# A change to a kernel

A Trainium2 kernel in raw Bass. Each change is traced through the code before it is run; then its result is given, and at the end why.

## The inputs

From the reference program:

~~~python
kernel_name = 'mk_seq_postln_d2_jaxref_r8_4bdee6'
~~~

The reference program's inputs, by name, type and shape:

~~~text
L0_attn_x: float32 [8, 256, 256]
L0_attn_Wq: float32 [16, 128, 256]
L0_attn_Wk: float32 [16, 128, 256]
L0_attn_Wv: float32 [16, 128, 256]
L0_ffn_router_w: float32 [256, 16]
L0_ffn_router_b: float32 [16]
L0_ffn_expert_w: float32 [256, 256]
L0_ffn_expert_b: float32 [256]
L1_attn_W: float32 [512, 256]
L1_attn_b: float32 [512]
L1_ffn_rms_weight: float32 [256]
L1_ffn_router_w: float32 [256, 8]
L1_ffn_w_gate: float32 [8, 256, 128]
L1_ffn_w_up: float32 [8, 256, 128]
L1_ffn_w_down: float32 [8, 128, 256]
L1_ffn_sw_gate: float32 [256, 128]
L1_ffn_sw_up: float32 [256, 128]
L1_ffn_sw_down: float32 [128, 256]
~~~

## The kernel

This version passes the check below. Parts that the changes do not touch are left out, as marked.

~~~python
from contextlib import ExitStack
import concourse.bass as bass
from concourse import mybir
F32 = mybir.dt.float32
BF16 = mybir.dt.bfloat16
I32 = mybir.dt.int32
F32R = mybir.dt.float32r
ACT = mybir.ActivationFunctionType
ALU = mybir.AluOpType
AX = mybir.AxisListType
P = 128
NB, T, C = 8, 256, 256
TT = T // P
NT = NB * TT
HC = 128
NH, HD = 16, 8
# ... lines 17 to 34 left out
ROWS = 27
N_LATER = 6
FILL_SLOTS = (9, 10)
Q_LATE = 1
VB = 4
LAG = 3
VW = 32
NEG = -1.0e30
SCALE = float(HD) ** -0.5
# ... lines 44 to 50 stand in the diff
Q = 4
QT = NT // Q
QN = QT * P
ON_DVE = 3
BEGIN = (0, 1, 3, 5)
FIRST_EXPERT = 13
MISC = 14
def program(nc, x_in, Wq, Wk, Wv, r0_w, r0_b, e0_w, e0_b, W1, b1, rms_w, r1_w, w_gate, w_up, w_down,
            sw_gate, sw_up, sw_down, out):
    with ExitStack() as whole:
        def keep(name, shape, dt=F32):
            return whole.enter_context(nc.sbuf_tensor(name, shape, dt))
        m = Kept()
        m.x = keep("x", [P, NT, C])
        m.y0 = keep("y0", [P, NT, C])
        m.sg = keep("sg", [P, NT, E0])
        m.ident = keep("ident", [P, P])
        m.half_neg = keep("half_neg", [P, NT])
# ... lines 69 to 74 stand in the diff
        m.b1 = keep("b1s", [P, 4])
        m.rms = keep("rms", [P, 2])
        m.r1w = keep("r1w", [P, 2, E1])
        m.r1_hi = keep("r1_hi", [P, 2, E1])
        m.r1_lo = keep("r1_lo", [P, 2, E1])
        m.w_lo = keep("w_lo", [P, 3, E1 + 1, 2, FF])
        m.w_hi = keep("w_hi", [P, 3, E1 + 1, 2, FF])
# ... lines 82 to 87 stand in the diff
    pass
def attention(nc, m, x_in, Wq, Wk, Wv, r0_w, r0_b, e0_w, e0_b, W1, b1, rms_w, r1_w, w_gate, w_up, w_down,
              sw_gate, sw_up, sw_down):
    with ExitStack() as ctx:
        x, sg, ident, half_neg, y0 = m.x, m.sg, m.ident, m.half_neg, m.y0
        def sb(name, shape, dt=F32):
            return ctx.enter_context(nc.sbuf_tensor(name, shape, dt))
        def psum(name, shape, dt=F32):
            return ctx.enter_context(nc.psum_tensor(name, shape, dt))
        def sem(name):
            return ctx.enter_context(nc.semaphore(name))
        def at_least(eng, s, n):
            if n > 0:
                eng.wait_ge(s, n)
# ... lines 102 to 106 left out
        in_T = sb("in_T", [P, 2, T])
        xT = sb("xT", [P, 2, 2, T])
# ... lines 109 to 111 left out
        kT = sb("kT", [P, 2, PAIRS, T], BF16)
        qT = sb("qT", [P, 2, 2, PAIRS, T], BF16)
# ... lines 114 to 117 left out
        nmT = sb("nmT", [2 * 3 * PAIRS, T], BF16)
        probs = sb("probs", [P, 2, 6, 512])
        oT = sb("oT", [P, 2, 2, 2, T])
# ... lines 121 to 135 left out
        ld_x = [sem(f"ld_x{b}") for b in range(NB)]
# ... lines 137 to 141 left out
        a_ps, a_max = sem("a_ps"), sem("a_max")
        nm_tok, nmT_ps, nmT_sb, nm_rows = sem("nm_tok"), sem("nmT_ps"), sem("nmT_sb"), sem("nm_rows")
        b_ps, b_exp, b_cut, pv_ps, o_sb = sem("b_ps"), sem("b_exp"), sem("b_cut"), sem("pv_ps"), sem("o_sb")
        ot_ps = sem("ot_ps")
        ln_mv, ln_rs, ln_x = sem("ln_mv"), sem("ln_rs"), sem("ln_x")
        xT_ps, xT_sb = sem("xT_ps"), sem("xT_sb")
        lg_ps, lg_in, lg_sub, lg_exp, s_tok = sem("lg_ps"), sem("lg_in"), sem("lg_sub"), sem("lg_exp"), sem("s_tok")
        o_div, added, filled = sem("o_div"), sem("added"), sem("filled")
        v_fixed, q_zero = sem("v_fixed"), sem("q_zero")
# ... lines 151 to 156 stand in the diff
            return [0 <= s + ahead[n] < NB for n in range(MISC)]
        NMT, QKV0, QKV1, FILL2, FILL3, XT, LG, OT0, OT1, Y0, Y1, FILL0, FILL1, INT = range(MISC)
        ahead = {NMT: -1, QKV0: 1, QKV1: 1, FILL2: 0, FILL3: 0, XT: -3, LG: -3, OT0: -2, OT1: -2, Y0: -3, Y1: -3,
                 FILL0: 1, FILL1: 1, INT: 2}
        fills = [FILL0, FILL1, FILL2, FILL3]
        emptied = {NMT: (nmT_sb, 1, 1), OT0: (o_div, 2, 1), OT1: (o_div, 2, 2), INT: (inT_sb, 1, 1),
                   QKV0: (part_r, 2, 1), QKV1: (part_r, 2, 2), XT: (xT_sb, 1, 1),
                   LG: (lg_in, 1, 1), FILL0: (q_sb, 8, 2), FILL1: (q_sb, 8, 4),
# ... lines 165 to 177 left out
        def _(sp):
            sp.dma_start(x[:, 0:TT, :], x_in[0].rearrange("(n p) c -> p n c", p=P)).then_inc(ld_x[0], 16)
            for i, w in enumerate((Wq, Wk, Wv)):
# ... lines 181 to 183 left out
            for b in range(1, NB):
# ... lines 185 to 191 left out
            for dst, src in later:
                sp.dma_start(dst, src, allow_slow_non_contiguous=True).then_inc(ld_later, 16)
            def expert_in(e):
                if e >= 2:
                    sp.wait_ge(wlo_ok, 3 * (e - 1))
                gate, up, down = (sw_gate, sw_up, sw_down) if e == 0 else (w_gate[e - 1], w_up[e - 1], w_down[e - 1])
                sp.dma_start(w_in[:, e % 2, 0], gate.rearrange("(k p) f -> p k f", p=P)).then_inc(ld_e[e], 16)
                sp.dma_start(w_in[:, e % 2, 1], up.rearrange("(k p) f -> p k f", p=P)).then_inc(ld_e[e], 16)
                sp.dma_start(w_in[:, e % 2, 2], down.rearrange("f (k d) -> f k d", k=2)).then_inc(ld_e[e], 16)
            expert_in(0)
            for b in range(NB):
# ... lines 203 to 208 left out
            sp.wait_ge(ld_later, 16 * N_LATER)
# ... lines 210 to 212 left out
        def _(pool):
# ... lines 214 to 221 left out
            pool.affine_select(out=causal[:, :, :], in_=causal[:, :, :], compare_op=ALU.is_ge, fill=NEG, base=0,
                               pattern=[[0, 4], [-1, P]], channel_multiplier=1).then_inc(consts, 1)
            beside = vaug[:, :, :, :, HD:].rearrange("p b t h d -> p (b t h) d")
            pool.memset(beside, 0.0).then_inc(v_fixed, 1)
            pool.wait_ge(v_fixed, 1)
            pool.memset(beside[:, :, 0:1], 1.0).then_inc(v_fixed, 1)
            for par in range(2):
                other = slice(64 - 64 * par, P - 64 * par)
                pool.wait_ge(*((v_fixed, 2) if par == 0 else (q_zero, 1)))
# ... lines 231 to 236 stand in the diff
                pool.affine_select(out=m.same[:, 0, :], in_=m.same[:, 0, :], compare_op=ALU.not_equal, fill=1.0,
                                   base=-E0 * c, pattern=[[-1, E0]], channel_multiplier=1).then_inc(masks, 1)
            pool.wait_ge(masks, NB + 1)
            pool.tensor_copy(m.same[:, 1:, :], m.same[:, 0:1, :].to_broadcast([P, NB - 1, E0])).then_inc(masks, 1)
            pool.wait_ge(masks, NB + 2)
            pool.affine_select(out=m.before[:, :, :], in_=m.same[:, :, :], compare_op=ALU.is_gt, fill=0.0, base=0,
                               pattern=[[E0, NB], [0, E0]], channel_multiplier=-1).then_inc(masks, 1)
            def cut(b, u, lo, hi):
                pool.wait_ge(b_exp, 12 * b + 6 * u + hi)
                w = P if lo == 0 else T
                part = probs[:, u, lo:hi, :].rearrange("p c (h t) -> p (c h) t", t=w)[:, :, 0:P]
                pool.affine_select(out=part, in_=part, compare_op=ALU.is_ge, fill=0.0, base=0,
                                   pattern=[[0, 8], [1, P]], channel_multiplier=-1).then_inc(b_cut, 1)
            def add_attn(b):
                for t in range(TT):
                    pool.wait_ge(o_div, TT * b + t + 1)
                    xv = x[:, TT * b + t, 0:HC].rearrange("p (r a d) -> p a r d", a=2, d=HD)
                    pool.tensor_tensor(xv, xv, attn[:, t, :, :, :], ALU.add).then_inc(added, 1)
            def scales(b):
                pool.wait_ge(ln_mv, b + 1)
                at_least(pool, ln_x, TT * b)
                pool.tensor_tensor(rstd[:, :], mv[:, :, 1], half_neg[:, 0:TT], ALU.pow).then_inc(ln_rs, 1)
                pool.wait_ge(ln_rs, 2 * b + 1)
                pool.tensor_tensor(shift[:, :], mv[:, :, 0], rstd[:, :], ALU.mult).then_inc(ln_rs, 1)
            def weights_low(r):
                pool.wait_ge(whi_ok, r + 1)
                pool.tensor_tensor(weight_row(m.w_lo, r).bitcast(F32R), raw_row(r), weight_row(m.w_hi, r), ALU.subtract
                                   ).then_inc(wlo_ok, 1)
            def add_bias(b):
                pool.wait_ge(y0_sb, TT * (b + 1))
                yv = y0[:, TT * b:TT * (b + 1), :]
                pool.tensor_tensor(yv, yv, m.e0b[:, :].unsqueeze(1).to_broadcast([P, TT, C]), ALU.add
                                   ).then_inc(y0_ok, 1)
            for s in range(-2, NB + 3):
                cur, prev = 0 <= s - 1 < NB, 0 <= s - 2 < NB
                if 0 <= s - 3 < NB:
# ... lines 273 to 279 left out
                    add_attn(s - 2)
                if cur:
                    cut(s - 1, 1, 0, 2)
                for r in rows_of(s):
                    weights_low(r)
                if s == NB:
                    pool.wait_ge(r1_ok, 1)
                    pool.tensor_tensor(m.r1_lo[:, :, :].bitcast(F32R), m.r1w[:, :, :], m.r1_hi[:, :, :], ALU.subtract
# ... lines 288 to 293 stand in the diff
        N_CONST = 3
        @block.scalar
        def _(act):
            act.wait_ge(wT_ps, 1)
            act.copy(wT[:, :], misc[0][:, 0:3 * P]).then_inc(wT_sb, 1)
            def nmT_out(b):
                act.wait_ge(nmT_ps, b + 1)
                at_least(act, nm_rows, 32 * b)
                act.copy(nmT[:, :], misc[NMT % 2][:, :].bitcast(BF16)[0:48, 0:T]).then_inc(nmT_sb, 1)
            def inT_out(b):
                act.wait_ge(inT_ps, b + 1)
                act.copy(in_T[:, b % 2, :], misc[INT % 2][:, 0:T]).then_inc(inT_sb, 1)
            def qkv_out(b, t):
# ... lines 307 to 313 left out
                act.copy(vaug[:, b % VB, t, :, 0:HD],
# ... lines 315 to 317 left out
                act.copy(stacks[:, b % 2, :, t, :, 0:HD],
                         bank[:, 0:2 * P].rearrange("p (a h d) -> p a h d", a=2, d=HD)).then_inc(part_a, 1)
            def exps(b, k):
# ... lines 321 to 323 left out
                if k % 6 == 0:
                    at_least(act, pv_ps, 2 * b + u - 1)
                act.activation(probs[:, u, k % 6, :], bbank[n % 3][:, :], ACT.Exp, scale=SCALE).then_inc(b_exp, 1)
            def o_out(b, u):
                act.wait_ge(pv_ps, 2 * b + u + 1)
                if u == 0:
                    at_least(act, ot_ps, TT * (b - 1))
                act.copy(oT[:, b % 2, u, :, :], obank[:, :].rearrange("p (a t) -> p a t", a=2)).then_inc(o_sb, 1)
            def xT_out(b):
                act.wait_ge(xT_ps, b + 1)
                at_least(act, y0_ps, TT * (b - 1))
                act.copy(xT[:, b % 2, :, :],
                         misc[XT % 2][:, :].rearrange("p (k t) -> p k t", k=2)).then_inc(xT_sb, 1)
            def y0_out(b, t):
                act.wait_ge(y0_ps, TT * b + t + 1)
                act.copy(y0[:, TT * b + t, :], misc[(Y0 + t) % 2][:, 0:C]).then_inc(y0_sb, 1)
            def weights_high(r):
                if r % 3 == 0:
                    act.wait_ge(ld_e[r // 3], 48)
                act.copy(weight_row(m.w_hi, r).bitcast(F32R), raw_row(r)).then_inc(whi_ok, 1)
            def fill_out(b, f):
# ... lines 345 to 347 left out
                act.copy(kT[:, b % 2, 2 * f:2 * f + 2, :], fill_view(b, f)[:, 1]).then_inc(k_sb, 1)
            def normalise(b):
                act.wait_ge(ln_rs, 2 * b + 2)
                for t in range(TT):
                    xv = x[:, TT * b + t, :]
                    act.activation(xv, xv, ACT.Identity, bias=shift[:, t:t + 1], scale=rstd[:, t:t + 1]
# ... lines 354 to 357 left out
            for s in range(-2, NB + 3):
                def has(n):
                    return uses(s)[n]
                for k in range(12):
# ... lines 362 to 372 left out
                    if k in FILL_SLOTS and has(FILL0):
                        fill_out(s + 1, FILL_SLOTS.index(k))
                    elif k == 11 and has(INT):
                        inT_out(s + 2)
                    b, kb = (s - 2, k + 12 - LAG) if k < LAG else (s - 1, k - LAG)
                    if 0 <= b < NB:
                        exps(b, kb)
                    if k in SPLIT_SLOTS:
# ... lines 381 to 386 stand in the diff
                    if k == V1_SLOTS[1] and has(OT0):
                        o_out(s - 2, 1)
                    if k == 11 and has(NMT):
                        o_out(s - 1, 0)
                    if k == SOFT_SLOT + 1 and has(LG):
                        lg_out(s - 3)
        @block.vector
        def _(dve):
            ticks = [0]
            def tick(ins):
                ticks[0] += 1
                ins.then_inc(dve_c, 1)
                return ticks[0]
# ... lines 400 to 404 left out
            def maxima(b, k):
# ... lines 406 to 409 left out
                if k == 0:
                    at_least(dve, nm_tok, b)
# ... lines 412 to 414 left out
            def neg_max(b):
                dve.wait_ge(a_max, 12 * (b + 1))
                at_least(dve, nmT_ps, b)
                v = tick(dve.tensor_scalar(nm[:, :, :, 0, :], mx[:, :, :, :], -1.0, None, ALU.mult))
                for i in range(2):
                    dve.wait_ge(dve_c, v)
                    src = mx if i == 0 else nmr
                    v = tick(dve.scalar_tensor_tensor(
                        nmr[:, :, :, :].rearrange("p t a r -> p (t a) r"),
                        src[:, :, :, :].rearrange("p t a r -> p (t a) r"), -1.0 if i == 0 else 1.0,
                        nm[:, :, :, i, :].rearrange("p t a r -> p (t a) r"), ALU.mult, ALU.subtract))
                    dve.wait_ge(dve_c, v)
                    w = dve.tensor_copy(nm[:, :, :, i + 1, :], nmr[:, :, :, :])
                    if i == 0:
                        v = tick(w)
                    else:
                        w.then_inc(nm_tok, 1)
            def qk_rest(b, t):
                dve.wait_ge(part_a, TT * b + t + 1)
                at_least(dve, parts, TT * (b - 1) + t + 1)
                dve.tensor_tensor(rest[:, t, :].rearrange("p (a h d) -> p a h d", a=2, d=HD),
                                  misc[(QKV0 + t) % 2][:, 0:2 * P].rearrange("p (a h d) -> p a h d", a=2, d=HD),
                                  stacks[:, b % 2, :, t, :, 0:HD], ALU.subtract).then_inc(part_r, 1)
            def qk_parts(b, t):
                stack = stacks[:, b % 2]
                q, k = stack[:, 0, t, :, :], stack[:, 1, t, :, :]
                first = stack[:, :, t, :, 0:HD]
                dve.wait_ge(part_r, TT * b + t + 1)
                dve.tensor_copy(rest_b[:, t, :], rest[:, t, :]).then_inc(part_b, 1)
                dve.tensor_copy(q[:, :, HD:3 * HD].rearrange("p h (i d) -> p h i d", i=2),
                                     first[:, 0].unsqueeze(2).to_broadcast([P, NH, 2, HD]))
                dve.tensor_copy(k[:, :, 3 * HD:4 * HD], first[:, 1])
                dve.tensor_copy(k[:, :, 5 * HD:6 * HD], first[:, 1])
# ... lines 448 to 453 left out
                dve.tensor_tensor(q[:, :, 5 * HD:6 * HD], rst[:, 0], sec[:, 0], ALU.subtract)
                dve.tensor_tensor(k[:, :, 2 * HD:3 * HD], rst[:, 1], sec[:, 1], ALU.subtract).then_inc(parts, 1)
# ... lines 456 to 464 left out
            def residual(b, t):
# ... lines 466 to 468 left out
                at_least(dve, o_div, tile)
                v = tick(dve.reciprocal(rden[:, :], o[:, :, HD]))
                dve.wait_ge(dve_c, v)
                at_least(dve, added, tile - 1)
                dve.tensor_tensor(attn[:, t, :, :, :].rearrange("p a r d -> p (a r) d"), o[:, :, 0:HD],
                                  rden[:, :].unsqueeze(2).to_broadcast([P, NH, HD]), ALU.mult
                                  ).then_inc(o_div, 1)
            def statistics(b):
                for t in range(TT):
                    dve.wait_ge(added, TT * b + t + 1)
                    v = tick(dve.bn_stats(bst[:, t, :], x[:, TT * b + t, :]))
                at_least(dve, ln_x, TT * b)
                for t in range(TT):
                    dve.wait_ge(dve_c, v)
                    v = tick(dve.bn_aggr(mv[:, t, :], bst[:, t, :]))
                dve.wait_ge(dve_c, v)
                tick(dve.tensor_scalar(mv[:, :, 0], mv[:, :, 0], -1.0, None, ALU.mult))
                dve.tensor_scalar(mv[:, :, 1], mv[:, :, 1], LN_EPS, None, ALU.add).then_inc(ln_mv, 1)
            def softmax_a(b):
                dve.wait_ge(lg_ps, b + 1)
                at_least(dve, lg_exp, b)
                dve.tensor_tensor(lg[:, :, :], misc[LG % 2][:, 0:TT * E0].rearrange("p (t e) -> p t e", e=E0),
                                  rb0[:, :].unsqueeze(1).to_broadcast([P, TT, E0]), ALU.add
                                  ).then_inc(lg_in, 1)
                dve.wait_ge(lg_in, b + 1)
                v = tick(dve.tensor_reduce(lgm[:, :], lg[:, :, :], AX.X, ALU.max))
                dve.wait_ge(dve_c, v)
                dve.tensor_tensor(lg[:, :, :], lg[:, :, :], lgm[:, :].unsqueeze(2).to_broadcast([P, TT, E0]),
                                  ALU.subtract).then_inc(lg_sub, 1)
            def softmax_b(b):
                dve.wait_ge(lg_exp, b + 1)
                sv = sg[:, TT * b:TT * (b + 1), :]
                v = tick(dve.tensor_reduce(lgm[:, :], sv, AX.X, ALU.add))
                dve.wait_ge(dve_c, v)
                v = tick(dve.reciprocal(lgm[:, :], lgm[:, :]))
                dve.wait_ge(dve_c, v)
                dve.tensor_tensor(sv, sv, lgm[:, :].unsqueeze(2).to_broadcast([P, TT, E0]), ALU.mult
                                  ).then_inc(s_tok, 1)
            for s in range(-2, NB + 3):
                def has(n):
                    return uses(s)[n]
                for k in range(12):
# ... lines 511 to 518 left out
                    if 0 <= s < NB:
# ... lines 520 to 531 left out
        def _(pe):
# ... lines 533 to 538 left out
            def scores_a(b, k):
# ... lines 540 to 547 left out
                at_least(pe, a_max, n - 1)
                w = P if c < 2 else T
# ... lines 550 to 552 left out
                for j, pair in enumerate(pairs):
# ... lines 554 to 556 left out
            def scores_b(b, k):
# ... lines 558 to 562 left out
                at_least(pe, b_exp, n - 2)
                w, t0, s0 = (P, P, P) if c < 2 else (T, 0, 0)
                for j, pair in enumerate(pairs):
                    mm = pe.matmul(bank[:, j * w:(j + 1) * w], kT[:, b % 2, pair, s0:s0 + P],
                                   qT[:, b % 2, par, pair, t0:T], start=True, stop=True)
                mm.then_inc(b_ps, 1)
            def values(b, u, par):
                if par == 0:
                    pe.wait_ge(b_cut, 4 * b + 2 * u + 2)
                    at_least(pe, o_sb, 2 * b + u)
                for j in range(4):
                    h = 8 * u + 2 * j + par
                    pe.matmul(obank[32 * j:32 * j + 32, par * T:(par + 1) * T], vaug[:, b % VB, 0, h, :],
                              probs[:, u, 2 + 2 * (j // 2) + par, (j % 2) * T:(j % 2 + 1) * T],
                              start=True, stop=False)
                for j in range(4):
                    h = 8 * u + 2 * j + par
                    mm = pe.matmul(obank[32 * j:32 * j + 32, par * T + P:(par + 1) * T], vaug[:, b % VB, 1, h, :],
# ... lines 581 to 646 left out
            def y0_tile(b, t):
                free_bank(b - ahead[Y0], Y0 + t)
                if b == 0 and t == 0:
                    pe.wait_ge(ld_later, 16 * N_LATER)
# ... lines 651 to 654 left out
            for s in range(-2, NB + 3):
                def has(n):
                    return uses(s)[n]
                for k in range(12):
                    if 0 <= s < NB:
# ... lines 660 to 680 left out
                    if 0 <= b < NB:
                        scores_b(b, kb)
                    if k in V1_SLOTS and has(OT0):
                        values(s - 2, 1, k - V1_SLOTS[0])
                    if k in (10, 11) and has(NMT):
                        values(s - 1, 0, k - 10)
def rest_of_layers(nc, m, out):
    with ExitStack() as ctx:
        x, sg, ident, half_neg, y0 = m.x, m.sg, m.ident, m.half_neg, m.y0
        def sb(name, shape, dt=F32):
            return ctx.enter_context(nc.sbuf_tensor(name, shape, dt))
        def psum(name, shape, dt=F32):
            return ctx.enter_context(nc.psum_tensor(name, shape, dt))
        def sem(name):
            return ctx.enter_context(nc.semaphore(name))
        def at_least(eng, s, n):
            if n > 0:
                eng.wait_ge(s, n)
        w_hi, w_lo, r1_hi, r1_lo = m.w_hi, m.w_lo, m.r1_hi, m.r1_lo
        prob = sb("prob", [P, 2, P])
# ... lines 701 to 708 stand in the diff
        gsum = sb("gsum", [P, NT])
        w1T = sb("w1T", [P, 2, 2 * C])
        w1T_hi = sb("w1T_hi", [P, 2, 2 * C])
        w1T_lo = sb("w1T_lo", [P, 2, 2 * C])
        x2_hi = sb("x2_hi", [P, 2, 2, QN])
        x2_lo = sb("x2_lo", [P, 2, 2, QN])
        b1h = sb("b1h", [P, 2])
        hid = y0[:, :, :].rearrange("p (q n) c -> p q (n c)", q=Q).rearrange("p q (k t) -> p q k t", k=2)
        with ExitStack() as first:
            gate = first.enter_context(nc.sbuf_tensor("gate", [P, Q, 2, QN], F32))
            val = first.enter_context(nc.sbuf_tensor("val", [P, Q, 2, QN], F32))
# ... lines 720 to 733 left out
        w1 = sb("w1", [P, NT, E1])
        half = sb("half", [P, 2, QN])
        act_in = sb("act_in", [P, 2, QN])
        act_hi = sb("act_hi", [P, 2, QN])
        act_lo = sb("act_lo", [P, 2, QN])
        tr = [psum(f"tr{i}", [P, 512]) for i in range(2)]
        mm = [psum(f"mm{i}", [P, 512]) for i in range(4)]
        zb, gb, ub = mm[0:2], mm[2], mm[3]
# ... lines 742 to 747 stand in the diff
        rr_ok = sem("rr_ok")
        ln_dve = [sem(f"ln{i}_dve") for i in range(3)]
        ln_act = [sem(f"ln{i}_act") for i in range(3)]
        x2_ps, x2_sb = sem("x2_ps"), sem("x2_sb")
        z_ps, z_sb, g_ok, scanned, h_ps, h_add = (sem("z_ps"), sem("z_sb"), sem("g_ok"), sem("scanned"),
                                                  sem("h_ps"), sem("h_add"))
        sq_ok, ms_ok, xr_ok, xr_ps, hT_ok = sem("sq_ok"), sem("ms_ok"), sem("xr_ok"), sem("xr_ps"), sem("hT_ok")
        lg_ps, lg_sub, lg_exp, w_ok = sem("lg1_ps"), sem("lg1_sub"), sem("lg1_exp"), sem("w_ok")
        gu_ps, sil_ok, act_ok, dn_ps, dn_add = sem("gu_ps"), sem("sil_ok"), sem("act_ok"), sem("dn_ps"), sem("dn_add")
        dve_c, act_c = sem("dve_c2"), sem("act_c2")
        stored = sem("stored")
        x2_low, w1_low = sem("x2_low"), sem("w1_low")
# ... lines 760 to 765 stand in the diff
        for t in range(FIRST_EXPERT + Q * EX + 2):
            stages = [(t - b, q) for q, b in enumerate(BEGIN) if 0 <= t - b < STAGES]
            steps.append((t - FIRST_EXPERT, stages))
        tr_uses = []
        for _, stages in steps:
            for g, q in stages:
                if g in (TURN, HID, TURN1, ROUTE0):
                    tr_uses.append((g, q))
        tr_read = {TURN: x2_low, HID: h_add, TURN1: hlo_ok}
        block = ctx.enter_context(nc.Block())
        def tr_free(pe, g, q, i):
# ... lines 777 to 779 left out
            before = tr_uses[:k] if i == 0 else [u for u in tr_uses[:k] if u[0] != ROUTE0]
            if not before:
                return pe.wait_ge(g_sb, 1)
            pg, pq = before[-1]
# ... lines 784 to 794 left out
        def normalise(eng, i, q, tiles):
            eng.wait_ge(ln_rs[i], 2 * (q + 1))
            for n in tiles:
                n += QT * q
                if eng is nc.scalar:
                    w = nc.scalar.activation(x[:, n, :], x[:, n, :], ACT.Identity, bias=shift[:, n:n + 1],
                                             scale=rstd[:, n:n + 1])
                else:
                    w = eng.tensor_scalar(x[:, n, :], x[:, n, :], rstd[:, n:n + 1], shift[:, n:n + 1], ALU.mult,
                                          ALU.add)
# ... lines 805 to 807 left out
            eng.wait_ge(ln_act[i], (QT - ON_DVE) * (q + 1))
        @block.sync
        def _(sp):
            for q in range(Q):
                normed(sp, 2, q)
                for h in range(2):
                    sp.dma_start(out[2 * q + h].rearrange("(n p) c -> p n c", p=P),
                                 x[:, QT * q + TT * h:QT * q + TT * (h + 1), :]).then_inc(stored, 16)
# ... lines 816 to 821 stand in the diff
                                   ).then_inc(w1_low, 1)
            def scales(i, q):
                n0, n1 = QT * q, QT * (q + 1)
                pool.wait_ge(ln_mv[i], q + 1)
                if i > 0:
                    normed(pool, i - 1, q)
                pool.tensor_tensor(rstd[:, n0:n1], mv[:, n0:n1, 1], half_neg[:, 0:QT], ALU.pow
                                   ).then_inc(ln_rs[i], 1)
                pool.wait_ge(ln_rs[i], 2 * q + 1)
                pool.tensor_tensor(shift[:, n0:n1], mv[:, n0:n1, 0], rstd[:, n0:n1], ALU.mult).then_inc(ln_rs[i], 1)
            def sigmoid(q, k):
                pool.wait_ge(z_sb, 4 * q + 2 * k + 1)
                gv = gate[:, q, k, :]
                pool.tensor_scalar(gv, gv, 0.5, 0.5, ALU.mult, ALU.add).then_inc(g_ok, 1)
# ... lines 836 to 848 left out
            def expert(i, side):
                if i < Q * EX:
                    pool.wait_ge(hi_ok, i + 1)
                    at_least(pool, dn_ps, 2 * (i - 1))
                    for h in range(2):
                        at = slice(h * QN // 2, (h + 1) * QN // 2)
                        pool.tensor_tensor(act_lo[:, i % 2, at].bitcast(F32R), act_in[:, i % 2, at], act_hi[:, i % 2, at],
                                           ALU.subtract).then_inc(lo_ok, 1)
                if i > 0 and i % EX == 0:
                    scales(2, i // EX - 1)
                side()
# ... lines 860 to 870 stand in the diff
                    act.wait_ge(x2_ps, 2 * q + k + 1)
                    at_least(act, z_ps, 4 * (q - 1))
                    act.copy(x2_hi[:, q % 2, k, :].bitcast(F32R), tr[k][:, :]).then_inc(x2_sb, 1)
            def squash(q, k):
                act.wait_ge(z_ps, 4 * q + 2 * k + 1)
                act.activation(gate[:, q, k, :], zb[0][:, :], ACT.Tanh, bias=b1h[:, k:k + 1],
                               scale=0.5).then_inc(z_sb, 1)
                act.wait_ge(z_ps, 4 * q + 2 * k + 2)
                act.activation(val[:, q, k, :], zb[1][:, :], ACT.Tanh,
                               bias=m.b1[:, 2 + k:3 + k]).then_inc(z_sb, 1)
            def squares(q):
                normed(act, 1, q)
                for n in range(QT * q, QT * (q + 1)):
                    at_least(act, sq_ok, n)
                    act.activation(sq[:, :], x[:, n, :], ACT.Square, accum_out=ss[:, n:n + 1]).then_inc(sq_ok, 1)
            def hT_out(q):
                for k in range(2):
                    act.wait_ge(xr_ps, 2 * q + k + 1)
                    act.activation(hT_hi[:, q, k, :].bitcast(F32R), tr[k][:, :], ACT.Copy,
# ... lines 890 to 907 left out
            def expert(i, side):
                if 0 < i <= Q * EX:
                    j = i - 1
                    act.wait_ge(act_ok, j + 1)
                    at_least(act, dn_ps, 2 * (j - 1))
                    act.copy(act_hi[:, j % 2, :].bitcast(F32R), act_in[:, j % 2, :]).then_inc(hi_ok, 1)
                if i < Q * EX:
                    act.wait_ge(gu_ps, 2 * i + 1)
                    at_least(act, act_ok, i - 1)
                    act.activation(half[:, i % 2, :], gb[:, :], ACT.Tanh, scale=0.5).then_inc(sil_ok, 1)
                if i > 1 and i % EX == 1:
                    normalise(act, 2, i // EX - 1, range(ON_DVE, QT))
                side()
            follow(stage, expert)
        @block.vector
        def _(dve):
            ticks = [0]
            def tick(ins):
# ... lines 926 to 961 stand in the diff
            v = tick(dve.tensor_tensor(lim[:, 1:2], lim[:, 0:1], tot[:, 1:2], ALU.subtract))
            dve.wait_ge(dve_c, v)
            v = tick(dve.tensor_tensor(lim[:, :], lim[:, :], tot[:, 3:5], ALU.subtract))
            dve.wait_ge(dve_c, v)
            for j in range(2):
                v = tick(dve.scalar_tensor_tensor(tie[:, j, :], nth[:, j, :], lim[:, j:j + 1], tie[:, j, :],
                                                  ALU.is_le, ALU.mult))
            dve.wait_ge(dve_c, v)
            v = tick(dve.tensor_tensor(over[:, :, :], over[:, :, :], tie[:, :, :], ALU.add))
            dve.wait_ge(dve_c, v)
            dve.tensor_tensor(over[:, :, :], over[:, :, :], prob[:, :, :], ALU.mult).then_inc(chosen, 1)
            dve.wait_ge(g_ps, 1)
            dve.tensor_reduce(gsum[:, :].rearrange("p (j c) -> p j c", j=2),
                              tr[0][:, 0:2 * P].rearrange("p (j c e) -> p j c e", j=2, e=E0), AX.X, ALU.add
                              ).then_inc(g_sb, 1)
            dve.wait_ge(g_sb, 1)
            def statistics(i, q):
                n0, n1 = QT * q, QT * (q + 1)
                for n in range(n0, n1):
                    v = tick(dve.bn_stats(bst[:, n, :], x[:, n, :]))
                dve.wait_ge(dve_c, v)
                for n in range(n0, n1):
                    v = tick(dve.bn_aggr(mv[:, n, :], bst[:, n, :]))
                dve.wait_ge(dve_c, v)
                tick(dve.tensor_scalar(mv[:, n0:n1, 0], mv[:, n0:n1, 0], -1.0, None, ALU.mult))
                dve.tensor_scalar(mv[:, n0:n1, 1], mv[:, n0:n1, 1], LN_EPS, None, ALU.add).then_inc(ln_mv[i], 1)
            def add_experts(q):
                for n in range(QT * q, QT * (q + 1)):
                    v = tick(dve.scalar_tensor_tensor(x[:, n, :], y0[:, n, :], gsum[:, n:n + 1], x[:, n, :],
                                                      ALU.mult, ALU.add))
                dve.wait_ge(dve_c, v)
                statistics(0, q)
            def recur(q):
                for k in range(2):
                    dve.wait_ge(g_ok, 2 * q + k + 1)
                    dve.wait_ge(z_sb, 4 * q + 2 * k + 2)
                    for h in range(2):
                        at = slice(T * h, T * (h + 1))
                        w = dve.tensor_tensor_scan(hid[:, q, k, at], gate[:, q, k, at], val[:, q, k, at], 0.0,
                                                   ALU.mult, ALU.add)
                    w.then_inc(scanned, 1)
            def add_hidden(q):
                for i in range(2):
                    dve.wait_ge(h_ps, 2 * q + i + 1)
                    xv = x[:, QT * q + 2 * i:QT * q + 2 * i + 2, :]
                    dve.tensor_tensor(xv, xv, tr[i][:, :].rearrange("p (n c) -> p n c", n=2), ALU.add
# ... lines 1008 to 1010 left out
            def mean_square(q):
                n0, n1 = QT * q, QT * (q + 1)
                dve.wait_ge(sq_ok, n1)
                dve.tensor_scalar(ss[:, n0:n1], ss[:, n0:n1], 1.0 / C, RMS_EPS, ALU.mult, ALU.add).then_inc(ms_ok, 1)
            def over_rms(q):
                dve.wait_ge(rr_ok, q + 1)
                at_least(dve, xr_ps, 2 * q)
                for t in range(QT):
                    n = QT * q + t
                    dve.tensor_scalar(xr[:, t, :], x[:, n, :], rr[:, n:n + 1], None, ALU.mult).then_inc(xr_ok, 1)
            def h_low(q):
                for k in range(2):
                    dve.wait_ge(hT_ok, 2 * q + k + 1)
                    dve.scalar_tensor_tensor(hT_lo[:, q, k, :].bitcast(F32R), tr[k][:, :], m.rms[:, k:k + 1],
                                             hT_hi[:, q, k, :], ALU.mult, ALU.subtract).then_inc(hlo_ok, 1)
            wide = [P, QT, E1]
            def route_in(q):
                dve.wait_ge(lg_ps, q + 1)
                at_least(dve, w_ok, q)
                z = tr[0][:, 0:QT * E1].rearrange("p (n e) -> p n e", e=E1)
                v = tick(dve.tensor_reduce(red[:, :], z, AX.X, ALU.max))
                dve.wait_ge(dve_c, v)
                dve.tensor_tensor(lg1[:, :, :], z, red[:, :].unsqueeze(2).to_broadcast(wide), ALU.subtract
                                  ).then_inc(lg_sub, 1)
            def route_out(q):
                dve.wait_ge(lg_exp, q + 1)
                v = tick(dve.tensor_reduce(red[:, :], p1[:, :, :], AX.X, ALU.add))
                dve.wait_ge(dve_c, v)
                v = tick(dve.reciprocal(red[:, :], red[:, :]))
                dve.wait_ge(dve_c, v)
                v = tick(dve.tensor_tensor(p1[:, :, :], p1[:, :, :], red[:, :].unsqueeze(2).to_broadcast(wide),
                                           ALU.mult))
                dve.wait_ge(dve_c, v)
                for n in range(QT):
                    v = tick(dve.max(top[:, n, :], p1[:, n, :]))
                dve.wait_ge(dve_c, v)
                v = tick(dve.tensor_tensor(red[:, :], top[:, :, 0], top[:, :, 1], ALU.add))
                v = tick(dve.memset(top[:, :, TOP1:], -1.0))
                dve.wait_ge(dve_c, v)
                v = tick(dve.reciprocal(red[:, :], red[:, :]))
                wv = w1[:, QT * q:QT * (q + 1), :]
                for n in range(QT):
                    v = tick(dve.match_replace(out=w1[:, QT * q + n, :], in_to_replace=top[:, n, :],
                                               in_values=p1[:, n, :], imm_value=0.0))
                dve.wait_ge(dve_c, v)
                v = tick(dve.tensor_tensor(wv, p1[:, :, :], wv, ALU.subtract))
                dve.wait_ge(dve_c, v)
                dve.scalar_tensor_tensor(wv, wv, 0.5, red[:, :].unsqueeze(2).to_broadcast(wide), ALU.mult, ALU.mult
                                         ).then_inc(w_ok, 1)
            def stage(g, q):
# ... lines 1061 to 1064 left out
                elif g == TURN:
                    for k in range(2):
                        dve.wait_ge(x2_sb, 2 * q + k + 1)
                        at_least(dve, z_ps, 4 * (q - 1))
                        dve.tensor_tensor(x2_lo[:, q % 2, k, :].bitcast(F32R), tr[k][:, :], x2_hi[:, q % 2, k, :],
                                          ALU.subtract).then_inc(x2_low, 1)
# ... lines 1071 to 1086 left out
            def gated(i):
                h = half[:, i % 2, :]
                dve.wait_ge(sil_ok, i + 1)
                dve.scalar_tensor_tensor(h, h, 1.0, gb[:, :], ALU.add, ALU.mult).then_inc(mul_ok, 1)
                dve.wait_ge(gu_ps, 2 * (i + 1))
                dve.wait_ge(mul_ok, i + 1)
                at_least(dve, lo_ok, 2 * (i - 1))
                dve.tensor_tensor(act_in[:, i % 2, :], h, ub[:, :], ALU.mult
                                  ).then_inc(act_ok, 1)
            def add_down(i):
# ... lines 1097 to 1099 left out
                for t in range(QT):
# ... lines 1101 to 1107 left out
                    dve.scalar_tensor_tensor(x[:, n, :], d, share, x[:, n, :], ALU.mult, ALU.add
# ... lines 1109 to 1121 left out
        @block.tensor
        def _(pe):
            for j in range(2):
                w = pe.transpose(tr[0][:, j * P:(j + 1) * P],
                                 sg[:, NB * j:NB * (j + 1), :].rearrange("p c e -> p (c e)"), ident[:, :])
            w.then_inc(pr_ps, 1)
            for k in range(2):
                for d in range(4):
                    w = pe.transpose(mm[k][:, d * P:(d + 1) * P], m.w1_nat[:, d, k * P:(k + 1) * P], ident[:, :])
# ... lines 1131 to 1143 stand in the diff
            w.then_inc(g_ps, 1)
            pe.wait_ge(w1_low, 2)
            def x2_T(q):
                normed(pe, 0, q)
                for k in range(2):
                    tr_free(pe, TURN, q, k)
                    for t in range(QT):
                        w = pe.transpose(tr[k][:, t * P:(t + 1) * P], x[:, QT * q + t, k * P:(k + 1) * P],
                                         ident[:, :])
                    w.then_inc(x2_ps, 1)
            def three_passes(dst, a, b, first=True, last=True):
                for n, (u, v) in enumerate(((0, 0), (0, 1), (1, 0))):
                    w = pe.matmul(dst, a[u].bitcast(F32R), b[v].bitcast(F32R), start=first and n == 0,
                                  stop=last and n == 2)
                return w
            def linear(q, k):
                for j in range(2):
                    d = 2 * j + k
                    at_least(pe, z_sb, 4 * q + 2 * k + j - 1)
# ... lines 1163 to 1169 left out
            def hidden_T(q):
                pe.wait_ge(scanned, 2 * (q + 1))
                for i in range(2):
                    tr_free(pe, HID, q, i)
                    for t in range(2):
                        for k in range(2):
                            n = 2 * i + t
                            w = pe.transpose(tr[i][:, (2 * t + k) * P:(2 * t + k + 1) * P],
                                             hid[:, q, k, n * P:(n + 1) * P], ident[:, :])
                    w.then_inc(h_ps, 1)
            def h_T(q):
                pe.wait_ge(xr_ok, QT * (q + 1))
                for k in range(2):
                    tr_free(pe, TURN1, q, k)
                    for t in range(QT):
                        w = pe.transpose(tr[k][:, t * P:(t + 1) * P], xr[:, t, k * P:(k + 1) * P], ident[:, :])
                    w.then_inc(xr_ps, 1)
            def logits(q):
                pe.wait_ge(hlo_ok, 2 * (q + 1))
                tr_free(pe, ROUTE0, q, 0)
                for t in range(QT):
                    for k in range(2):
                        at = slice(t * P, (t + 1) * P)
                        w = three_passes(tr[0][:, t * E1:(t + 1) * E1], (hT_hi[:, q, k, at], hT_lo[:, q, k, at]),
# ... lines 1194 to 1206 left out
            def gate_up(i):
# ... lines 1208 to 1210 left out
                for j, (bank, free) in enumerate(((gb, mul_ok), (ub, act_ok))):
                    at_least(pe, free, i)
# ... lines 1213 to 1216 left out
            def down(i):
                e = i % EX
                pe.wait_ge(hi_ok, i + 1)
                for t in range(QT):
                    if t % 2 == 0:
                        pe.wait_ge(lo_ok, 2 * i + t // 2 + 1)
                        at_least(pe, dn_add, QT * (i - 1) + t + 2)
# ... lines 1224 to 1240 left out
def kernel(**inputs):
# ... lines 1242 to 1250 left out
    out = nc.dram_tensor("out", (NB, T, C), F32, kind="ExternalOutput").ap()
    program(nc, *args, out)
    return run_bass_kernel_spmd(nc, [arrays], core_ids=[0]).results[0]["out"]
~~~

## The check

Each version is built for the chip and then run in the instruction-level simulator with its race detector on. The run must end, and the outputs must be finite and agree with the reference within bounds. A version can fail by a data race, a semaphore race, a deadlock, NaN or inf, wrong values, a read of memory that it has not written, or a refusal by the build. The simulator fills memory that was never written with NaN and refuses most reads of bytes that still belong to an earlier tile.

## Change 1, to the kernel above

~~~diff
--- before.py
+++ after.py
@@ -44,7 +44,9 @@
 LN_EPS = 1e-5
 E0 = 16
 TOP = NB * T // E0
-BITS = 30
+BITS, LOW = 30, 14
+ROUNDS, FIRST_LOW = BITS // 2, (BITS - LOW) // 2
+N_TABLES = 6 + 2 * (ROUNDS + 1) + 4
 E1, TOP1 = 8, 2
 FF = 128
 RMS_EPS = 1e-6
@@ -69,6 +71,11 @@
         m.same = keep("same", [P, NB, E0], BF16)
         m.before = keep("before", [P, NB, E0], BF16)
         m.ones = keep("ones", [P, P])
+        m.step = keep("step", [P, ROUNDS + 1, 4])
+        m.sign = keep("sign", [P, 4])
+        m.fan = keep("fan", [P, 4])
+        m.fans = keep("fans", [P, ROUNDS + 1, 4])
+        m.first = keep("first", [P, 2, 4])
         m.e0w = keep("e0w", [P, 2, C])
         m.e0b = keep("e0b", [P, C])
         m.w1_nat = keep("w1_nat", [P, 4, C])
@@ -82,6 +89,8 @@
         attention(nc, m, x_in, Wq, Wk, Wv, r0_w, r0_b, e0_w, e0_b, W1, b1, rms_w, r1_w, w_gate, w_up, w_down,
                   sw_gate, sw_up, sw_down)
         rest_of_layers(nc, m, out)
+def quantum(r):
+    return 2.0 ** (BITS - LOW - 2 - 2 * r)
 def weight_row(weights, r):
     return weights[:, r % 3, r // 3].rearrange("p k f -> p (k f)")
 class Kept:
@@ -151,6 +160,7 @@
         dve_c, act_c, pool_c = sem("dve_c"), sem("act_c"), sem("pool_c")
         ld_later, masks = sem("ld_later"), sem("masks")
         ld_e = [sem(f"ld_e{e}") for e in range(E1 + 1)]
+        tables = sem("tables")
         y0_ps, y0_sb, y0_ok = sem("y0_ps"), sem("y0_sb"), sem("y0_ok")
         whi_ok, wlo_ok, r1_ok = sem("whi_ok"), sem("wlo_ok"), sem("r1_ok")
         def uses(s):
@@ -231,6 +241,20 @@
                 pool.memset(qT[other, :, par, :, :].bitcast(F32), 0.0).then_inc(q_zero, 1)
             pool.wait_ge(q_zero, 2)
             pool.memset(m.ones[:, :], 1.0).then_inc(pool_c, 1)
+            pool.memset(m.sign[:, 0:3], 1.0).then_inc(tables, 1)
+            pool.memset(m.sign[:, 3:4], -1.0).then_inc(tables, 1)
+            for j in range(4):
+                pool.memset(m.fan[:, j:j + 1], -3.0 if j == 3 else float(j)).then_inc(tables, 1)
+            pool.wait_ge(tables, 6)
+            for r in range(ROUNDS + 1):
+                pool.tensor_scalar(m.step[:, r, :], m.sign[:, :], quantum(r), None, ALU.mult).then_inc(tables, 1)
+                pool.tensor_scalar(m.fans[:, r, :], m.fan[:, :], quantum(r), None, ALU.mult).then_inc(tables, 1)
+            for i, unit in enumerate((1.0, 2.0 ** -LOW)):
+                pool.tensor_scalar(m.first[:, i, :], m.sign[:, :], -0.5 * unit, None, ALU.mult).then_inc(tables, 1)
+            pool.wait_ge(tables, N_TABLES - 2)
+            for i in range(2):
+                pool.tensor_tensor(m.first[:, i, :], m.first[:, i, :], m.fans[:, i * FIRST_LOW, :], ALU.add
+                                   ).then_inc(tables, 1)
             pool.memset(m.same[:, 0, :], 0.0).then_inc(masks, 1)
             for c in range(NB):
                 pool.wait_ge(masks, c + 1)
@@ -288,6 +312,7 @@
                                        ).then_inc(r1_ok, 1)
                 if 0 <= s - 3 < NB:
                     add_bias(s - 3)
+            pool.wait_ge(tables, N_TABLES)
             pool.wait_ge(y0_ok, NB)
             pool.wait_ge(wlo_ok, ROWS)
             pool.wait_ge(r1_ok, 2)
@@ -381,6 +406,7 @@
                         for r in rows_of(s)[SPLIT_SLOTS.index(k):SPLIT_SLOTS.index(k) + 1]:
                             weights_high(r)
                     if k == 9 and s == NB:
+                        act.wait_ge(ld_later, 16 * N_LATER)
                         act.copy(m.r1_hi[:, :, :].bitcast(F32R), m.r1w[:, :, :]).then_inc(r1_ok, 1)
                     if k == NORM_SLOT and has(XT):
                         normalise(s - 3)
@@ -701,8 +727,18 @@
         over = sb("over", [P, 2, P])
         tie = sb("tie", [P, 2, P])
         nth = sb("nth", [P, 2, P])
-        cand = sb("cand", [P, 1], I32)
-        flip = sb("flip", [P, 1], I32)
+        upper = sb("upper", [P, 2 * P], I32)
+        lower = sb("lower", [P, 2 * P], I32)
+        frac = sb("frac", [P, 2 * P])
+        fine = sb("fine", [P, 2 * P])
+        junk = sb("junk", [P, 2 * P], BF16)
+        above = sb("above", [P, 2 * P], BF16)
+        thr = sb("thr", [P, 2, 4])
+        pre = sb("pre", [P, 4])
+        met = sb("met", [P, 3])
+        kth = sb("kth", [P, 1])
+        cand = sb("cand", [P, 1])
+        need = sb("need", [P, 3])
         cnt = sb("cnt", [P, 3], BF16)
         lim = sb("lim", [P, 2])
         tot = sb("tot", [P, 5])
@@ -742,6 +778,8 @@
         dn = [psum(f"dn{i}", [P, 512]) for i in range(2)]
         pr_ps, pr_sb, w1_ps, w1_sb = sem("pr_ps"), sem("pr_sb"), sem("w1_ps"), sem("w1_sb")
         cand_ok, counted, totals = sem("cand_ok"), sem("counted"), sem("totals")
+        counted_a, lower_ok, frac_ok, fine_ok = sem("counted_a"), sem("lower_ok"), sem("frac_ok"), sem("fine_ok")
+        prob_ok = sem("prob_ok")
         chosen, g_ps, g_sb = sem("chosen"), sem("g_ps"), sem("g_sb")
         ln_mv = [sem(f"ln{i}_mv") for i in range(3)]
         ln_rs = [sem(f"ln{i}_rs") for i in range(3)]
@@ -760,6 +798,8 @@
         mul_ok, hi_ok, lo_ok = sem("mul_ok"), sem("hi_ok"), sem("lo_ok")
         hlo_ok = sem("hlo_ok")
         EX = E1 + 1
+        def thresholds(r):
+            return m.first[:, r // FIRST_LOW, :] if r in (0, FIRST_LOW) else thr[:, r % 2, :]
         (ADD, NORM, TURN, LIN0, LIN1, SCAN, HID, NORM1, RMS, SCALE1, TURN1, ROUTE0, ROUTE1) = range(13)
         STAGES = 13
         steps = []
@@ -816,6 +856,8 @@
             sp.wait_ge(stored, 16 * NB)
         @block.gpsimd
         def _(pool):
+            pool.wait_ge(lower_ok, 1)
+            pool.tensor_scalar(frac[:, :], lower[:, :], 2.0 ** -LOW, -0.5, ALU.mult, ALU.add).then_inc(frac_ok, 1)
             for k in range(2):
                 pool.wait_ge(w1_sb, 2 * (k + 1))
                 pool.tensor_tensor(w1T_lo[:, k, :].bitcast(F32R), w1T[:, k, :], w1T_hi[:, k, :], ALU.subtract
@@ -860,11 +902,27 @@
             follow(stage, expert)
         @block.scalar
         def _(act):
+            def count(r):
+                act.wait_ge(cand_ok, r)
+                if r == 0:
+                    act.wait_ge(pr_sb, 1)
+                if r == FIRST_LOW:
+                    act.wait_ge(fine_ok, 1)
+                values = upper if r < FIRST_LOW else fine
+                with nc.allow_low_precision(reason="even whole numbers up to 256"):
+                    act.activation(junk[:, :], values[:, :], ACT.Sign, bias=thresholds(r)[:, 3:4],
+                                   accum_out=cnt[:, 2:3]).then_inc(counted_a, 1)
+            count(0)
+            act.wait_ge(lower_ok, 1)
+            act.copy(prob[:, :, :], tr[0][:, 0:2 * P].rearrange("p (j t) -> p j t", j=2)).then_inc(prob_ok, 1)
             for k in range(2):
                 act.wait_ge(w1_ps, k + 1)
                 act.copy(w1T_hi[:, k, :].bitcast(F32R), mm[k][:, :]).then_inc(w1_sb, 1)
                 act.copy(w1T[:, k, :], mm[k][:, :]).then_inc(w1_sb, 1)
+                count(k + 1)
             act.mul(b1h[:, :], m.b1[:, 0:2], 0.5).then_inc(act_c, 1)
+            for r in range(3, ROUNDS):
+                count(r)
             act.wait_ge(act_c, 1)
             def x2_out(q):
                 for k in range(2):
@@ -926,36 +984,50 @@
                 ticks[0] += 1
                 ins.then_inc(dve_c, 1)
                 return ticks[0]
+            v = tick(dve.memset(need[:, 0:2], float(TOP)))
+            v = tick(dve.memset(need[:, 2:3], 2.0 * TOP - NB * T))
             dve.wait_ge(pr_ps, 1)
-            dve.tensor_copy(prob[:, :, :], tr[0][:, 0:2 * P].rearrange("p (j t) -> p j t", j=2)).then_inc(pr_sb, 1)
-            dve.memset(cand[:, :], 1 << (BITS - 1)).then_inc(cand_ok, 1)
+            bits = tr[0][:, 0:2 * P].bitcast(I32)
+            dve.tensor_scalar(upper[:, :], bits, LOW, None, ALU.logical_shift_right).then_inc(pr_sb, 1)
             dve.wait_ge(pr_sb, 1)
-            for r in range(BITS):
-                bit = 1 << (BITS - 1 - r)
-                dve.wait_ge(cand_ok, r + 1)
-                at_least(dve, totals, r)
-                dve.tensor_scalar(over[:, :, :].rearrange("p j t -> p (j t)"),
-                                  prob[:, :, :].rearrange("p j t -> p (j t)"), cand[:, :].bitcast(F32), None,
-                                  ALU.is_ge, ALU.add, accum_out=cnt[:, 0:1]).then_inc(counted, 1)
+            for r in range(ROUNDS):
+                now, then = thresholds(r), thr[:, (r + 1) % 2, :]
+                at_least(dve, cand_ok, r)
+                if r == FIRST_LOW:
+                    dve.wait_ge(frac_ok, 1)
+                    dve.scalar_tensor_tensor(fine[:, :], upper[:, :], thr[:, r % 2, 0:1], frac[:, :], ALU.subtract,
+                                             ALU.add).then_inc(fine_ok, 1)
+                    dve.wait_ge(fine_ok, 1)
+                values = upper if r < FIRST_LOW else fine
+                for j in range(2):
+                    w = dve.tensor_scalar(above[:, :], values[:, :], now[:, 1 + j:2 + j], None, ALU.is_ge, ALU.add,
+                                          accum_out=cnt[:, j:j + 1])
+                w.then_inc(counted, 1)
+                if r == 0:
+                    dve.tensor_scalar(lower[:, :], bits, (1 << LOW) - 1, None, ALU.bitwise_and).then_inc(lower_ok, 1)
+                v = tick(dve.scalar_tensor_tensor(pre[:, :], m.sign[:, :], now[:, 0:1], m.fans[:, r + 1, :], ALU.mult,
+                                                  ALU.add))
                 dve.wait_ge(totals, r + 1)
-                v = tick(dve.tensor_scalar(flip[:, :], tr[1][:, r % 2:r % 2 + 1], float(TOP), float(bit), ALU.is_lt,
-                                           ALU.mult))
-                dve.wait_ge(dve_c, v)
-                dve.scalar_tensor_tensor(cand[:, :], flip[:, :], bit >> 1, cand[:, :], ALU.bitwise_xor,
-                                         ALU.bitwise_xor).then_inc(cand_ok, 1)
-            dve.wait_ge(cand_ok, BITS + 1)
-            dve.tensor_scalar(over[:, :, :].rearrange("p j t -> p (j t)"),
-                              prob[:, :, :].rearrange("p j t -> p (j t)"), cand[:, :].bitcast(F32), None, ALU.is_gt,
+                v = tick(dve.scalar_tensor_tensor(met[:, :], tr[1][:, 4 * (r % 2):4 * (r % 2) + 3], 1.0, need[:, :],
+                                                  ALU.mult, ALU.is_ge, accum_out=kth[:, :]))
+                dve.wait_ge(dve_c, v)
+                dve.scalar_tensor_tensor(then, m.step[:, r, :], kth[:, :], pre[:, :], ALU.mult, ALU.add
+                                         ).then_inc(cand_ok, 1)
+            dve.wait_ge(cand_ok, ROUNDS)
+            v = tick(dve.tensor_scalar(cand[:, :], thr[:, ROUNDS % 2, 0:1], 0.5 * 2.0 ** -LOW, None, ALU.add))
+            dve.wait_ge(dve_c, v)
+            dve.wait_ge(prob_ok, 1)
+            dve.tensor_scalar(over[:, :, :].rearrange("p j t -> p (j t)"), fine[:, :], cand[:, :], None, ALU.is_gt,
                               ALU.add, accum_out=cnt[:, 0:1])
             for j in range(2):
-                w = dve.tensor_scalar(tie[:, j, :], prob[:, j, :], cand[:, :].bitcast(F32), None, ALU.is_equal,
+                w = dve.tensor_scalar(tie[:, j, :], fine[:, j * P:(j + 1) * P], cand[:, :], None, ALU.is_equal,
                                       ALU.add, accum_out=cnt[:, 1 + j:2 + j])
             w.then_inc(counted, 1)
-            dve.wait_ge(counted, BITS + 1)
+            dve.wait_ge(counted, ROUNDS + 1)
             for j in range(2):
                 v = tick(dve.tensor_tensor_scan(nth[:, j, :], m.ones[:, :], tie[:, j, :], 0.0, ALU.mult, ALU.add))
-            dve.wait_ge(totals, BITS + 1)
-            v = tick(dve.tensor_copy(tot[:, :], tr[1][:, 2:7]))
+            dve.wait_ge(totals, ROUNDS + 1)
+            v = tick(dve.tensor_copy(tot[:, :], tr[1][:, 8:13]))
             dve.wait_ge(dve_c, v)
             v = tick(dve.tensor_scalar(lim[:, 0:1], tot[:, 0:1], -1.0, float(TOP), ALU.mult, ALU.add))
             dve.wait_ge(dve_c, v)
@@ -1131,13 +1203,15 @@
                 w.then_inc(w1_ps, 1)
             same = m.same[:, :, :].rearrange("p c e -> p (c e)")
             before = m.before[:, :, :].rearrange("p c e -> p (c e)")
-            for r in range(BITS):
+            for r in range(ROUNDS):
                 pe.wait_ge(counted, r + 1)
+                pe.wait_ge(counted_a, r + 1)
                 at_least(pe, cand_ok, r)
-                pe.matmul(tr[1][:, r % 2:r % 2 + 1], same, cnt[:, 0:1], start=True, stop=True).then_inc(totals, 1)
-            pe.wait_ge(counted, BITS + 1)
-            pe.matmul(tr[1][:, 2:5], same, cnt[:, :], start=True, stop=True)
-            pe.matmul(tr[1][:, 5:7], before, cnt[:, 1:3], start=True, stop=True).then_inc(totals, 1)
+                pe.matmul(tr[1][:, 4 * (r % 2):4 * (r % 2) + 3], same, cnt[:, :], start=True, stop=True
+                          ).then_inc(totals, 1)
+            pe.wait_ge(counted, ROUNDS + 1)
+            pe.matmul(tr[1][:, 8:11], same, cnt[:, :], start=True, stop=True)
+            pe.matmul(tr[1][:, 11:13], before, cnt[:, 1:3], start=True, stop=True).then_inc(totals, 1)
             pe.wait_ge(chosen, 1)
             for j in range(2):
                 w = pe.transpose(tr[0][:, j * P:(j + 1) * P], over[:, j, :], ident[:, :])
~~~

### Trace

1. Hunks in order.
- Constants: BITS=30, LOW=14, ROUNDS=15, FIRST_LOW=8, N_TABLES=6+32+4=42.
- Kept tables: `step`, `sign`, `fan`, `fans`, `first`, under 0.6 KiB per partition. `quantum(r)` is 2^(14-2r).
- Attention: semaphore `tables`; Pool builds the tables and waits for 42 at its end; ACT gains a wait on `ld_later`.
- Second part: `upper`, `lower`, `frac`, `fine` (1 KiB each), `junk`, `above` (0.5 KiB each), small tiles, five semaphores.
- `thresholds(r)`; Pool's `frac`; ACT's `count` and `prob` copy; DVE's two-bit search; PE's three-column matmuls in `tr[1]`.

2. Table count. Two `sign` memsets and four `fan` memsets give 6, matching `pool.wait_ge(tables, 6)`. The 16-trip loop adds 32, giving 38; the two `first` scalings give 40, which is N_TABLES-2; the two in-place additions give 42. The read of `fans[:, 8, :]` lies inside 16 rows and follows the wait for 40. Every table read has its wait, and all increments come from Pool.

3. Table values. `sign` is (1,1,1,-1), `fan` is (0,1,2,-3). `first[0]` becomes (-0.5, q-0.5, 2q-0.5, 0.5-3q) with q=2^14. The fourth entry is the bias of Sign, so Sign tests x against 3q-0.5. `first[1]` has the same form with unit 2^-14 and `fans[8]`, quantum 2^-2.

4. Does the search cover 30 bits? Rounds 0 to 7 use 2^14 down to 2^0, the 16 upper bits. Rounds 8 to 14 use 2^-2 down to 2^-14, the 14 lower bits. Probabilities up to 1.0 have bits below 2^30, so `upper` fits 16 bits. VectorE's fp32 arithmetic is exact on that.

5. Counting. DVE counts columns 0 and 1 over 256 elements, exact in bf16. ACT's sum of signs is even with magnitude at most 256, also exact. Over a group the sum is 2c-2048, compared with `2.0 * TOP - NB * T` = -1792, so c>=128. `met` sums three comparisons to k=0..3. `then` = `step[r]`*k + `sign`*base + `fans[r+1]`, giving base+qk in column 0 and its negation with -3q' in column 3. This agrees with the bias convention. Can Sign meet zero? Thresholds sit half a unit off the grid, and values near them are exact, so it cannot.

6. The change of scale at round 8. Round 7 writes `thr[:, 0]`; round 8 reads `thr[:, 8 % 2, 0:1]`, the same slot, holding U-0.5. `fine` = upper-U+0.5+lower*2^-14-0.5, which is exact near U. Far elements round but stay outside the 0 to 1 range. The round then starts from `first[1]`, base -0.5*2^-14. After round 14 `thr[:, 15 % 2]` plus half a unit is the exact kth value, so `is_gt` and `is_equal` on `fine` match the old comparison on bits.

7. Semaphores by hand. Round 0: DVE writes `upper`, `pr_sb`=1; ACT's `count(0)` waits for it and gives `counted_a`=1. DVE gives `counted`=1. PE waits for both, then `totals`=1; DVE gives `cand_ok`=1. ACT waits for `lower_ok`, issued by DVE before its wait on `totals`, so no cycle arises. ACT then needs `w1_ps`, whose transposes PE issues ahead of the rounds. Counts 1 and 2 follow the two k trips; 3 to 14 follow. Middle trip r=8: Pool's `frac_ok` needs only `lower_ok`; `fine_ok`=1 releases ACT. Last: `counted`=16 and `totals`=16, matching ROUNDS+1.

8. Reuse of `cnt` and `thr`. ACT's `cnt[:, 2:3]` write in round r waits on `cand_ok` r, which follows `totals` r, so PE has finished reading. DVE's write has the same wait. The final DVE write of `cnt[:, 1:3]` follows `cand_ok` 15, hence `counted_a` 15. `thr[:, r%2]`, read by ACT in round r, is rewritten in round r+1 only after `totals` r+2, which needs `counted_a` r+2. Closed by PE's two waits.

9. PSUM banks. `tr[0]` is read by DVE for `upper` and `lower`, then by ACT after `lower_ok`; DVE does not return there until `g_ps`. PE rewrites it after `chosen`, which follows `dve.wait_ge(prob_ok, 1)`. In `tr[1]`, DVE reads columns 4*(r%2) up to +3 before `cand_ok` r+1, and PE writes the next round after it. The final columns 8 to 12 match `tr[1][:, 8:13]`. The two final matmuls use disjoint columns, each closed with start and stop, so cleared bits lose nothing.

10. Same-engine DVE dependencies. `need` is not given its own wait, but `dve.wait_ge(pr_sb, 1)` is met by a later instruction of the FIFO queue. `pre`, `met` and `kth` are covered by the `dve_c` wait before `then`. `fine` has `fine_ok`. Is `above` a hazard? Two `tensor_scalar` instructions write it in succession with no wait between. Nothing reads `above`; DVE is strict FIFO, and the Trainium skill's page on VectorE says the next op does not start until the pipe empties, while warning that this does not protect a read after a write. Here only writes meet, so no reader can be hurt. The strictness of the detector on such a pair stays a small residue. The counts land in separate columns, and the second instruction's increment is the later one.

11. Operand rules. Shift and mask take int32 from PSUM with integer immediates and write int32 SBUF. `met` has one PSUM tensor input. Pool touches only SBUF. ACT's bf16 accumulator sits in `allow_low_precision`. The pointer scalars are fp32. The added wait on `ld_later` is for DMAs that SP issues unconditionally in the printed lines. Space grows about 6 KiB; the total cannot be formed with lines left out.

12. Weighing. No certain fault appears. The riskiest new accesses are ACT's write of `cnt[:, 2:3]` beside PE's read, closed by `act.wait_ge(cand_ok, r)` and `pe.wait_ge(counted_a, r + 1)`, and the doubled write of `above`, ordered by the queue. The forecast is that the version passes, with a race report on `above` as the leading alternative.

Verdict before the run: it passes the check (chance of passing: 76 in 100).

### Result

The version failed with a data race.

~~~text
RaceCondition: Single-core race (core 0)
WRITE(above) without proper synchronization with prior op WRITE(above) which is DVE instruction #495, but this WRITE is only synchronized with DVE instructions through #494.
Prior Instruction I-4476 : DVE TensorScalarPtr wait:S[pr_sb]>=1 out=[dt.bfloat16@above_set:[[256, 128], [1, 256]], dt.bfloat16@cnt_set:[[3, 128], [1, 1]]] in=[dt.int32@upper_set:[[256, 128], [1, 256]], dt.float32@first_set+1:[[8, 128], [1, 1]]] op0=AluOpType.is_ge reverse0=False op1=AluOpType.add reverse1=False apply_transpose=False is_tensor_scalar_addr=False is_scalar_tensor_tensor=False is_tensor_tensor_scan=False negate_second_output=False 
Current Instruction I-4477 : DVE TensorScalarPtr out=[dt.bfloat16@above_set:[[256, 128], [1, 256]], dt.bfloat16@cnt_set+1:[[3, 128], [1, 1]]] in=[dt.int32@upper_set:[[256, 128], [1, 256]], dt.float32@first_set+2:[[8, 128], [1, 1]]] op0=AluOpType.is_ge reverse0=False op1=AluOpType.add reverse1=False apply_transpose=False is_tensor_scalar_addr=False is_scalar_tensor_tensor=False is_tensor_tensor_scan=False negate_second_output=False  update:S[counted]++1
~~~

## Trying a fix

Step 10 already found this fault: its residue is the reported WRITE(above) pair, I-4476 (DVE #495) and I-4477, synchronized only through #494. Separate destinations are needed; `over` and `tie` are idle during the rounds, so they cost neither space nor a wait.

~~~diff
--- before.py
+++ after.py
@@ -733,5 +733,4 @@
         fine = sb("fine", [P, 2 * P])
         junk = sb("junk", [P, 2 * P], BF16)
-        above = sb("above", [P, 2 * P], BF16)
         thr = sb("thr", [P, 2, 4])
         pre = sb("pre", [P, 4])
@@ -1001,5 +1000,6 @@
                 values = upper if r < FIRST_LOW else fine
                 for j in range(2):
-                    w = dve.tensor_scalar(above[:, :], values[:, :], now[:, 1 + j:2 + j], None, ALU.is_ge, ALU.add,
+                    flags = (over, tie)[j][:, :, :].rearrange("p j t -> p (j t)")
+                    w = dve.tensor_scalar(flags, values[:, :], now[:, 1 + j:2 + j], None, ALU.is_ge, ALU.add,
                                           accum_out=cnt[:, j:j + 1])
                 w.then_inc(counted, 1)
~~~

The two counts of a round now write different tensors. Each is rewritten only after `cand_ok` r, which follows `totals` r and therefore `counted` r; the final writes of `over` and `tie` follow `cand_ok` 15. No increment changes, and space falls by 512 bytes per partition. The fault stopped the run in round 0, so a later one, such as the accumulation into `kth`, may still show. That leaves moderate risk. Chance of passing: 84 in 100.

The patched version passed the check.

The run confirms that no reported race is left and that no second fault fails the check; the patched version was not run on a chip. The patch cures the fault, since the two trips now write disjoint bytes and no wait was added. It gives up the bf16 tile for the discarded output, which goes to fp32 tiles instead. Separate destinations were not strictly needed: keeping `above`, with an increment added to the first trip and a wait for it before the second, would also order the pair. That form was not run.

## Why change 1 failed

The rule comes from the message: program order on VectorE's queue does not order two overlapping writes for the race detector. Before the change, each round had one such instruction, and it rewrote `over` only after `dve.wait_ge(cand_ok, r + 1)`.

No printed line reads `above`; it is only the output beside the counts. Whichever write lands last, no result changes, so only the checker objects (not run on a chip).

The trace in hindsight. Step 10 went wrong. It found the exact pair, noted "no wait between", and closed it with "Here only writes meet, so no reader can be hurt". That answers whether the values suffer, but the check also fails on an unordered pair of writes. Step 12 then called the doubled write "ordered by the queue", which no wait supports.

Step 10 also leaned on the Trainium skill's VectorE page for the next op waiting until the pipe empties. The same passage adds that an op which is not held starts earlier, and that was left out.

The printed code showed the contrast. Other back-to-back DVE writes in the search without a wait go to disjoint bytes: `need[:, 0:2]` and `need[:, 2:3]`, `tie[:, j, :]`, `nth[:, j, :]`. Where bytes are rewritten, as in `then`, `met` or `pre`, a wait lies between. In the search, `above[:, :]` alone was the same full slice in both trips. The deciding counts of steps 2, 5 and 7 hold: 42 table increments, the threshold -1792, and 16 for `counted` and `totals`.

To carry over. When a change loops an instruction for its accumulator output, check the discarded main output too: under this race detector, two VectorE writes to the same bytes need a wait or an explicit drain between them even if nothing reads those bytes.
